# A change to a kernel

A Trainium2 kernel in raw Bass. Each change is traced through the code before it is run; then its result is given, and at the end why.

## The inputs

From the reference program:

~~~python
kernel_name = 'mk_seq_postln_d2_jaxref_r4_3e02f0'
~~~

The reference program's inputs, by name, type and shape:

~~~text
L0_attn_sequence: float32 [1, 4096, 256]
L0_attn_A: float32 [256, 16]
L0_attn_W_B: float32 [16, 256]
L0_attn_b_B: float32 [16]
L0_attn_W_C: float32 [16, 256]
L0_attn_b_C: float32 [16]
L0_attn_W_Delta: float32 [1, 256]
L0_attn_b_Delta: float32 [1]
L0_attn_bias_Delta: float32 [1]
L0_ffn_Wr: float32 [256, 32]
L0_ffn_br: float32 [32]
L0_ffn_Wg_s: float32 [256, 128]
L0_ffn_bg_s: float32 [128]
L0_ffn_Wu_s: float32 [256, 128]
L0_ffn_bu_s: float32 [128]
L0_ffn_Wd_s: float32 [128, 256]
L0_ffn_bd_s: float32 [256]
L0_ffn_Wg: float32 [32, 256, 128]
L0_ffn_bg: float32 [32, 128]
L0_ffn_Wu: float32 [32, 256, 128]
L0_ffn_bu: float32 [32, 128]
L0_ffn_Wd: float32 [32, 128, 256]
L0_ffn_bd: float32 [32, 256]
L1_attn_in_proj_w: float32 [1024, 256]
L1_attn_conv_w: float32 [512, 4]
L1_attn_conv_b: float32 [512]
L1_attn_x_proj_w: float32 [96, 512]
L1_attn_dt_proj_w: float32 [512, 64]
L1_attn_dt_proj_b: float32 [512]
L1_attn_A_log: float32 [512, 16]
L1_attn_D_param: float32 [512]
L1_attn_out_proj_w: float32 [256, 512]
L1_ffn_Wm: float32 [256, 256]
L1_ffn_bm: float32 [256]
L1_ffn_expert_emb: float32 [32, 16]
L1_ffn_W1: float32 [16, 32, 128]
L1_ffn_b1: float32 [16, 128]
L1_ffn_W2: float32 [16, 128, 32]
L1_ffn_b2: float32 [16, 32]
L1_ffn_Wo: float32 [256, 256]
L1_ffn_bo: float32 [256]
~~~

## The kernel

This version passes the check below. Parts that the changes do not touch are left out, as marked.

~~~python
from contextlib import ExitStack
import concourse.bass as bass
from concourse import mybir
ALU = mybir.AluOpType
ACT = mybir.ActivationFunctionType
F32 = mybir.dt.float32
AX_X = mybir.AxisListType.X
P = 128
CH = 512
N_STATE = 16
DPT = P // N_STATE
QUAD = 32
NQ = P // QUAD
KPQ = QUAD // DPT
TPB = NQ * KPQ
EPS = 1e-5
class Norm:
# ... lines 18 to 35 left out
    def mean(self, pe, c, bank):
        pe.wait_ge(self.z_ready, c * 2 + 2 + self.FREE)
        self.nc.tensor.matmul(bank, self.avg, self.z[:, 0], start=True, stop=False)
        self.nc.tensor.matmul(bank, self.avg, self.z[:, 1], start=False,
                              stop=True).then_inc(self.mean_ready, 1)
# ... lines 41 to 54 left out
    def deviation(self, act, c, bank):
# ... lines 56 to 59 left out
        self.nc.scalar.activation(self.rstd[:], self.rstd[:], ACT.Exp, scale=-0.5).then_inc(self.rstd_ready, 1)
    def scale(self, dve, c):
# ... lines 62 to 67 left out
def over_chunks(eng, n_chunks, chunk):
    for c in range(n_chunks):
        chunk(c, c % 2, first=(c == 0), last=(c == n_chunks - 1))
def layer0(nc, xT, k, wa, wb, next_weights):
    T = xT.shape[2]
    NCH = T // CH
    NT = 2 * TPB
# ... lines 75 to 78 left out
    REP, AB, HR, HC, RING = 2, 4, 4, 8, 3
# ... lines 80 to 82 left out
    assert E1 == NT + 1 and E1 % RING == 0
    STEPS = E1
    Q_RES1, Q_MEAN_A, Q_CENTRE_A, Q_SQUARE_A, Q_VAR_A, Q_DEV_A, Q_SCALE_A = 3, 5, 6, 7, 8, 9, 11
    Q_LOGITS, Q_KEEP, Q_TURN, Q_AFF, Q_PICK, Q_BACK, Q_WEIGHTS, Q_STORE = 12, 13, 14, 15, 16, 18, 19, 20
# ... lines 87 to 90 left out
    with ExitStack() as ctx:
# ... lines 92 to 100 left out
        w_dram = nc.dram_tensor("ab_w_scratch", (2, E1, CH), F32, kind="Internal").ap()
# ... lines 102 to 104 left out
        a_cols = sb("a_cols", [P, NT])
        inv_a = sb("inv_a", [P, NT])
# ... lines 107 to 112 left out
        step = sb("step", [P, 2, CH])
        e_abs = sb("e_abs", [P, CH])
        err = sb("err", [P, CH])
        decay = sb("decay", [P, AB, CH])
        h = sb("h", [P, HR, CH])
        sel_in = h[:, 0:SEL * P // CH].rearrange("p a b -> p (a b)").rearrange("p (k m) -> p k m", k=SEL)
        carry = sb("carry", [P, NT])
# ... lines 120 to 123 left out
        gu = [sb(f"gu_{n}", [P, RING, GU], F32R) for n in ("high", "low")]
        dn = [sb(f"dn_{n}", [P, RING, D], F32R) for n in ("high", "low")]
        xb = [sb(f"xb_{n}", [P, 2, 2, CH], F32R) for n in ("high", "low")]
        tanh = sb("tanh", [P, CH])
        inner = sb("inner", [P, RING, CH])
        parts = [sb(f"inner_{n}", [P, RING, CH], F32R) for n in ("high", "low")]
# ... lines 130 to 149 left out
        step_part = sem("step_part")
        rep_ready = sem("rep_ready")
        decay_ready = sem("decay_ready")
        v_ready = sem("v_ready")
        drive_ready = sem("drive_ready")
        h_ready = sem("h_ready")
# ... lines 156 to 195 left out
        def below(c, limit):
            return not isinstance(c, int) or c < limit
        def has(i, name):
            if name in ("mean_a", "var_a", "logits", "turn", "back"):
                return below(i, NCH + 1) and not is_int(i, 0)
            if name in ("mean_b", "var_b"):
                return not is_int(i, 0, 1)
            return below(i, NCH - 1)
        def item(i, name):
# ... lines 205 to 219 left out
        def _(sp):
# ... lines 221 to 233 left out
            sp.dma_start(a_cols[:], wa["a_cols"]).then_inc(loaded, 16)
# ... lines 235 to 245 left out
            def store_weights(i, s):
                sp.wait_ge(work_left, item(i, "back") + 1)
# ... lines 248 to 277 left out
            over_chunks(sp, NCH, lambda c, s, first, last: iteration(c, s))
# ... lines 279 to 282 left out
        def _(pe):
            def take_work(i, name):
                pe.wait_ge(work_left, item(i, name))
# ... lines 286 to 292 left out
            def replicate(c, n):
# ... lines 294 to 296 left out
                pe.wait_ge(h_ready, c * NT + n + 1 + AB - REP)
                nc.tensor.matmul(rep_ps[n % REP][:], sel_rep[:, j % 2 * KPQ + kk, :], xa[:, 2 * m + j // 2, :],
                                 start=True, stop=True).then_inc(rep_ready, 1)
            def add_states(c, n):
# ... lines 301 to 303 left out
                pe.wait_ge(hc_ready, c * NT + n + 1 + HR)
# ... lines 305 to 342 left out
            def up(n, g, s):
                slot = (n - OFF) % RING
                if positive(g):
                    pe.wait_ge(inner_ready, g)
                x_of = 1 - s if n >= OFF else s
                for half in range(2):
                    for a, b in PARTS:
                        last = nc.tensor.matmul(up_ps[:], gu[a][:, slot, D + half * P:D + (half + 1) * P],
                                                xb[b][:, x_of, half, :], start=(half == 0 and (a, b) == (0, 0)),
                                                stop=(half == 1 and (a, b) == (1, 0)))
                last.then_inc(up_ready, 1)
            def start_sums(i, c):
                if positive(c):
                    pe.wait_ge(zb_ready, c * 2)
                pe.wait_ge(work_left, item(i, "back") + 1)
# ... lines 358 to 360 left out
            def down(e, g):
# ... lines 362 to 369 left out
            def iteration(i, s):
                for n in range(STEPS):
# ... lines 372 to 374 left out
                    if n + 1 < NT:
                        if below(i, NCH):
                            replicate(i, n + 1)
                    elif n == NT and below(i, NCH - 1):
                        replicate(i + 1, 0)
                    if valid(g):
                        up(n, g, s)
                    if valid(g - LAG):
                        if n - LAG == OFF:
                            start_sums(i, i - 1)
                        down((n - LAG - OFF) % E1, g - LAG)
                    if n % NQ == 2 and n < NT:
                        for t in range(n - 6, n - 2):
                            if t >= 0 and below(i, NCH):
                                add_states(i, t)
                            elif t < 0 and below(i, NCH + 1) and not is_int(i, 0):
                                add_states(i - 1, NT + t)
# ... lines 392 to 428 left out
            over_chunks(pe, NCH, lambda c, s, first, last: iteration(c, s))
# ... lines 430 to 432 left out
        def _(act):
            def spread(c, s, j, use):
# ... lines 435 to 438 left out
                else:
                    nc.scalar.activation(step[:, s, :], work_ps[:], ACT.Relu, bias=step_bias[:]).then_inc(soft, 1)
                    if positive(c):
                        act.wait_ge(step_part, c * 3)
                    nc.scalar.activation(e_abs[:], work_ps[:], ACT.Abs, bias=step_bias[:]).then_inc(work_left, 1)
            def exp_abs(c, use):
                act.wait_ge(work_left, use + 1)
                nc.scalar.activation(e_abs[:], e_abs[:], ACT.Exp, scale=-1.0).then_inc(soft, 1)
                act.wait_ge(soft, c * 5 + 2)
                nc.scalar.activation(err[:], e_abs[:], ACT.Identity, bias=1.0).then_inc(soft, 1)
                act.wait_ge(soft, c * 5 + 3)
                nc.scalar.activation(err[:], err[:], ACT.Identity, bias=-1.0).then_inc(soft, 1)
            def log_step(c):
                act.wait_ge(step_part, c * 3 + 1)
                nc.scalar.activation(e_abs[:], e_abs[:], ACT.Ln, bias=1.0).then_inc(soft, 1)
            def high_a(c, m):
                act.wait_ge(x_loaded, (c * 2 + m + 1) * 32)
# ... lines 456 to 461 stand in the diff
                if positive(g - RING + 1):
                    act.wait_ge(up_ready, g - RING + 1)
                nc.scalar.copy(gu[0][:, slot, :], raw_gu[:, slot, :]).then_inc(gu_high, 1)
            def split_dn(i, n, g):
                slot = (n - OFF) % RING
                act.wait_ge(dn_loaded[slot], turns(i, n) * 16)
                if positive(g - RING + 1):
                    act.wait_ge(down_ready, g - RING + 1)
                nc.scalar.copy(dn[0][:, slot, :], raw_d[:, slot, 0:D]).then_inc(dn_high, 1)
            def activate(i, n, g):
                slot = (n - OFF) % RING
                act.wait_ge(gate_ready, g + 1)
                act.wait_ge(dn_loaded[slot], turns(i, n) * 16)
                nc.scalar.activation(gate_ps[:], gate_ps[:], ACT.Identity, bias=raw_d[:, slot, D:D + 1]
                                     ).then_inc(biased, 1)
                act.wait_ge(biased, g + 1)
                if positive(g):
                    act.wait_ge(prod_ready, g)
                nc.scalar.activation(tanh[:], gate_ps[:], ACT.Tanh, scale=0.5).then_inc(tanh_ready, 1)
            def split_inner(e, g):
                act.wait_ge(inner_ready, g + 1)
                if positive(g - RING + 1):
                    act.wait_ge(down_ready, g - RING + 1)
                nc.scalar.copy(parts[0][:, e % RING, :], inner[:, e % RING, :]).then_inc(in_high, 1)
            def deviation(use, done, c):
                act.wait_ge(work_ready, use + 1)
                nc.scalar.activation(work_ps[:], work_ps[:], ACT.Ln, bias=k["eps"]).then_inc(done, 1)
            def deviation_exp(done, c):
                act.wait_ge(done, c * 2 + 1)
                nc.scalar.activation(work_ps[:], work_ps[:], ACT.Exp, scale=-0.5).then_inc(done, 1)
# ... lines 492 to 503 stand in the diff
                        split_inner((n - 1 - OFF) % E1, g - 1)
                    if valid(g + 2):
                        split_gu(i, n + 2, g + 2)
                    if valid(g):
                        split_dn(i, n, g)
                    if n == 1 and below(i, NCH):
                        high_a(i, 1)
                    if n == Q_SQUARE_A and has(i, "var_a"):
                        act.wait_ge(zca_ready, i * 2)
                        nc.scalar.activation(za[:], zc[:], ACT.Square).then_inc(sqa_ready, 1)
                    if n == Q_DEV_A and has(i, "var_a"):
                        deviation(item(i, "var_a"), deva_ready, i - 1)
                        deviation_exp(deva_ready, i - 1)
                    if n == Q_LOGITS and has(i, "logits"):
# ... lines 518 to 521 left out
                    if n == Q_KEEP and has(i, "logits"):
                        act.wait_ge(work_ready, item(i, "logits") + 1)
# ... lines 524 to 527 left out
                    if n == Q_AFF and has(i, "turn"):
                        act.wait_ge(work_ready, item(i, "turn") + 1)
# ... lines 530 to 533 left out
                    if n == Q_WEIGHTS and has(i, "back"):
                        act.wait_ge(work_ready, item(i, "back") + 1)
                        if not is_int(i, 1):
                            act.wait_ge(down_ready, (i - 2) * E1 + 1)
                        nc.scalar.copy(w_t[:], work_ps[0:E1, :])
                        nc.scalar.activation(w_half[:], work_ps[0:E1, :], ACT.Identity, scale=0.5
                                             ).then_inc(work_left, 1)
                    if has(i, "proj0"):
                        if n in Q_SPREAD:
                            j = Q_SPREAD.index(n)
                            if j == 0:
                                act.wait_ge(hc_ready, i * NT + HR)
                            spread(i + 1, 1 - s, j, item(i, f"proj{j}"))
                        if n == Q_SPREAD[0] + 1:
                            high_a(i + 1, 0)
                        if n == Q_SPREAD[2] + 1:
                            exp_abs(i + 1, item(i, "proj2"))
# ... lines 551 to 556 stand in the diff
                        if has(i, "proj2"):
                            log_step(i + 1)
                        if has(i, "var_b"):
                            deviation_exp(devb_ready, i - 2)
            act.wait_ge(const_ready, CONSTS)
            high_a(0, 0)
            for j in range(3):
# ... lines 564 to 569 stand in the diff
        @block.gpsimd
        def _(pool):
            def find_error(c):
                pool.wait_ge(soft, c * 5 + 4)
                nc.gpsimd.tensor_tensor(err[:], e_abs[:], err[:], ALU.subtract).then_inc(step_part, 1)
            def add_error(c, s):
                pool.wait_ge(step_part, c * 3 + 1)
                nc.gpsimd.tensor_tensor(step[:, s, :], step[:, s, :], err[:], ALU.add).then_inc(step_part, 1)
            def add_log(c, s):
                pool.wait_ge(step_part, c * 3 + 2)
                pool.wait_ge(soft, c * 5 + 5)
                nc.gpsimd.tensor_tensor(step[:, s, :], step[:, s, :], e_abs[:], ALU.add).then_inc(step_part, 1)
            def low_a(c, m):
                pool.wait_ge(xa_high, c * 2 + m + 1)
                rows, of = slice(P // 2, P), slice(2 * m, 2 * m + 2)
# ... lines 585 to 587 left out
            def weigh_state(c, s, n):
                pool.wait_ge(h_ready, c * NT + n + 1 + AB)
                pool.wait_ge(y_ready, c * NT + n + 1)
# ... lines 591 to 607 left out
            def iteration(i, s):
                for n in range(STEPS):
                    g = expert_at(i, n)
                    if n >= 1 and below(i, NCH):
                        weigh_state(i, s, n - 1)
                    if n == 2 and below(i, NCH):
                        pool.wait_ge(hc_ready, i * NT + n + HR)
                        low_a(i, 1)
                    if n == Q_SPREAD[0] + 2 and has(i, "proj0"):
                        pool.wait_ge(hc_ready, i * NT + n + HR)
# ... lines 618 to 640 left out
            over_chunks(pool, NCH, lambda c, s, first, last: iteration(c, s))
# ... lines 642 to 644 left out
        def _(dve):
            def scaled_input(c, s, n):
                if n == 0:
                    dve.wait_ge(work_left, 1 if is_int(c, 0) else item(c - 1, "proj0") + 1)
                dve.wait_ge(rep_ready, c * NT + n + 1)
# ... lines 650 to 652 left out
            def driving(c, n):
                dve.wait_ge(v_ready, c * NT + n + 1)
                dve.wait_ge(decay_ready, c * NT + n + 1)
                nc.vector.scalar_tensor_tensor(out=rep_ps[n % REP][:], in0=decay[:, n % AB, :], scalar=-1.0,
                                               in1=rep_ps[n % REP][:], op0=ALU.add, op1=ALU.mult
                                               ).then_inc(drive_ready, 1)
            def scan(c, n):
                dve.wait_ge(drive_ready, c * NT + n + 1)
                dve.wait_ge(hc_ready, c * NT + n + 1)
                if n % NQ == 0:
                    dve.wait_ge(carry_ready, c * (NT // NQ) + n // NQ + 1)
                nc.vector.tensor_tensor_scan(out=h[:, n % HR, :], data0=decay[:, n % AB, :],
                                             data1=rep_ps[n % REP][:], initial=carry[:, n:n + 1],
                                             op0=ALU.mult, op1=ALU.add).then_inc(h_ready, 1)
            def keep_last_states(c, n):
                dve.wait_ge(h_ready, c * NT + n + NQ + AB)
                nc.vector.reduce_max(carry[:, n:n + NQ], h[:, n % HR:n % HR + NQ, CH - 1:CH], axis=AX_X
                                     ).then_inc(carry_ready, 1)
            def residual_a(c, m):
                dve.wait_ge(y_ready, c * NT + TPB * (m + 1) + HC)
# ... lines 673 to 697 left out
            def scale(c, done):
# ... lines 699 to 701 left out
            def pick(i):
                c = i - 1
                dve.wait_ge(work_left, item(i, "turn") + 1)
# ... lines 705 to 723 left out
            def iteration(i, s):
                for n in range(STEPS):
                    g = expert_at(i, n)
                    tile = n < NT and below(i, NCH)
# ... lines 728 to 741 left out
                    if n == Q_SCALE_A and has(i, "var_a"):
                        dve.wait_ge(deva_ready, i * 2)
                        scale(i - 1, xa_done)
                        dve.wait_ge(xa_done, i * 2)
                        dve.sem_inc(work_left, 1)
                    if n == Q_PICK and has(i, "turn"):
                        pick(i)
                    if n == Q_PICK + 1 and has(i, "turn"):
                        share(i)
                    if n == Q_RES0 and below(i, NCH):
                        if not is_int(i, 0):
                            dve.wait_ge(work_ready, item(i, "var_a") + 1)
# ... lines 754 to 758 left out
                    if n == Q_SCALE_B and has(i, "var_b"):
                        dve.wait_ge(devb_ready, (i - 1) * 2)
                        scale(i - 2, xb_done)
                        dve.wait_ge(xb_done, (i - 1) * 2)
                        dve.sem_inc(work_left, 1)
            def centre_a(i):
                dve.wait_ge(work_ready, item(i, "mean_a") + 1)
# ... lines 766 to 770 left out
            def centre_b(i):
                dve.wait_ge(work_ready, item(i, "mean_b") + 1)
                if below(i, NCH + 1):
# ... lines 774 to 780 left out
            nc.vector.reciprocal(inv_a[:], a_cols[:]).then_inc(const_ready, 1)
# ... lines 782 to 786 left out
            dve.sem_inc(h_ready, AB)
            dve.sem_inc(carry_ready, NT // NQ)
            over_chunks(dve, NCH, lambda c, s, first, last: iteration(c, s))
            iteration(NCH, 0)
            iteration(NCH + 1, 1)
class ScanWeights:
    LOADS = 7 * 16
    def __init__(self, nc, ctx, w):
        D, DI = 2 * P, w["out_w"].shape[0]
        NM, RANK = DI // P, w["dt_w"].shape[0]
# ... lines 797 to 804 left out
        a_cols = sb("a_cols", [P, N_STATE * NM])
        self.w, self.loaded = w, ctx.enter_context(nc.semaphore("c_loaded"))
        self.all = in_w, x_w, dt_w, out_w, conv_w, vecs, a_cols, self.loaded
    def load(self, sp):
        w = self.w
        in_w, x_w, dt_w, out_w, conv_w, vecs, a_cols, loaded = self.all
# ... lines 811 to 816 left out
        sp.dma_start(a_cols[:], w["a_log_cols"]).then_inc(loaded, 16)
def layer1_scan(nc, xT, k, w, weights):
    T = xT.shape[2]
    NCH = T // CH
    DI = w["out_w"].shape[0]
    NM = DI // P
# ... lines 823 to 825 left out
    PAIR = 2
    PAIRS = NM // PAIR
    NU = N_STATE * PAIRS
    NT = NU * PAIR
    DEC, HR, HC, BC, BR = 8, 4, 4, 4, 2
    BLO = P - 2 * N_STATE
    F32R = mybir.dt.float32r
    with ExitStack() as ctx:
# ... lines 834 to 841 left out
        c_dram = nc.dram_tensor("c_c_scratch", (2, N_STATE, CH), F32, kind="Internal").ap()
        in_w, x_w, dt_w, out_w, conv_w, vecs, a_cols, loaded = weights.all
# ... lines 844 to 855 left out
        decay = sb("decay", [P, DEC, CH])
        h = sb("h", [P, HR, PAIR, CH])
        hc = sb("hc", [P, HC, PAIR, CH])
        carry = sb("carry", [P, NT])
# ... lines 860 to 882 left out
        decay_ready = sem("decay_ready")
        v_ready = sem("v_ready")
        h_ready = sem("h_ready")
# ... lines 886 to 907 left out
        def _(sp):
# ... lines 909 to 919 left out
            def chunk(c, s, first, last):
# ... lines 921 to 927 left out
        def _(pe):
            def project_x(r, m):
                if m == 0:
                    if is_int(r, 1):
                        pe.wait_ge(dtp_left, NM)
                    elif not is_int(r, 0):
                        pe.wait_ge(gp_left, (r - 1) * NM)
                elif m == 1:
# ... lines 936 to 966 left out
            def project_dt(r, m):
                if m == 0:
                    pe.wait_ge(xd_left, r * 2 + 2)
                elif m == 1:
# ... lines 971 to 979 left out
            def project_gate(c, m, first, last):
# ... lines 981 to 983 left out
                elif m == 1:
                    if not first:
# ... lines 986 to 994 left out
            def project_out(c, half, ms, last):
                if half == 0 and ms[0] == 0:
                    if last:
                        pe.wait_ge(gp_left, (c + 1) * NM)
                    else:
                        pe.wait_ge(cv_left, (c + 2) * NM + 3)
                if half == 1 and ms[0] == 0:
                    pe.wait_ge(z_ready, c * 2 + 1)
                for m in ms:
                    if half == 0 and m % PAIR == 0:
                        pe.wait_ge(gated, c * PAIRS + m // PAIR + 1)
                    done = nc.tensor.matmul(bank_a[:], out_w[:, m, half * P:(half + 1) * P], gate[:, m, :],
                                            start=(m == 0), stop=(m == NM - 1))
                if ms[-1] == NM - 1:
                    done.then_inc(out_ready, 1)
            def mean(c, last):
                pe.wait_ge(z_ready, c * 2 + 2)
                if not last:
                    pe.wait_ge(dtp_left, (c + 2) * NM + 3)
                elif not is_int(c, 0):
                    pe.wait_ge(scaled, c * 2)
                nc.tensor.matmul(bank_b[:], k["avg"], z[:, 0], start=True, stop=False)
                nc.tensor.matmul(bank_b[:], k["avg"], z[:, 1], start=False, stop=True).then_inc(mean_ready, 1)
# ... lines 1018 to 1023 left out
            def spread_b(c, s, q):
                if q == 0:
                    pe.wait_ge(b_low, c + 1)
                if not (is_int(c, 0) and q < BR):
                    pe.wait_ge(v_ready, c * NT + (q - BR + 1) * PAIR)
# ... lines 1029 to 1039 left out
            def chunk(c, s, first, last):
                r, t = c + 1, 1 - s
                for q in range(NU):
                    if q + 1 < NU:
                        spread_b(c, s, q + 1)
                    elif not last:
# ... lines 1046 to 1048 left out
                    elif q < 2 and not first:
                        add_states(c - 1, NU + q - 2)
                    if not last:
                        if q < 4:
                            project_x(r, q)
                        elif q < 12:
                            convolve(r, (q - 4) // 2, ((0, 1), (2, 3))[q % 2])
                        elif q in (14, 15):
                            project_u(r, t, ((0, 1), (2, 3))[q % 2])
                        elif 18 <= q < 22:
                            project_dt(r, q - 18)
                    if not first:
                        if q in (12, 13):
                            project_out(c - 1, 0, ((0, 1), (2, 3))[q % 2], last)
                        elif q in (16, 17):
                            project_out(c - 1, 1, ((0, 1), (2, 3))[q % 2], last)
                        elif q == 22:
                            mean(c - 1, last)
                        elif q == 26:
                            variance(c - 1)
                    if q in (23, 24, 25, 27):
                        project_gate(c, (23, 24, 25, 27).index(q), first, last)
# ... lines 1071 to 1086 left out
            project_out(NCH - 1, 0, (0, 1, 2, 3), True)
            project_out(NCH - 1, 1, (0, 1, 2, 3), True)
            mean(NCH - 1, True)
            variance(NCH - 1, end=True)
        @block.scalar
        def _(act):
# ... lines 1093 to 1122 left out
            def exp_abs(r, s):
                act.wait_ge(dtp_left, (r + 1) * NM)
                nc.scalar.activation(e[:], e[:], ACT.Exp, scale=-1.0).then_inc(w_ready, PAIRS)
# ... lines 1126 to 1132 left out
            def first_exp_abs(pair):
                ms = slice(pair * PAIR, (pair + 1) * PAIR)
                act.wait_ge(dtp_left, (pair + 1) * PAIR)
                nc.scalar.activation(e[:, ms], e[:, ms], ACT.Exp, scale=-1.0).then_inc(w_ready, 1)
# ... lines 1137 to 1155 left out
            def deviation(c):
# ... lines 1157 to 1159 left out
                nc.scalar.activation(bank_b[:], bank_b[:], ACT.Exp, scale=-0.5).then_inc(rstd_ready, 1)
            def keep_last_states(c, q):
                act.wait_ge(h_ready, c * NT + (q + 1) * PAIR + DEC)
                nc.scalar.copy(carry[:, q * PAIR:(q + 1) * PAIR], h[:, q % HR, :, CH - 1]).then_inc(carry_ready, 1)
            def chunk(c, s, first, last):
                r, t = c + 1, 1 - s
                for q in range(NU):
# ... lines 1167 to 1169 left out
                    for i in (q * PAIR, q * PAIR + 1):
                        m = pair * PAIR + i % PAIR
                        act.wait_ge(h_ready, c * NT + i + 1)
                        nc.scalar.activation(decay[:, i % DEC, :], dt[:, s, m, :], ACT.Exp,
                                             scale=a_cols[:, n * NM + m:n * NM + m + 1]).then_inc(decay_ready, 1)
                    if q >= HR:
                        keep_last_states(c, q - HR)
                    elif not first:
                        keep_last_states(c - 1, NU - HR + q)
                    if q == 0 and not first:
                        leave_gate(c - 1, 3)
                        activate_gate(c - 1)
                    if first and q == 2:
                        first_exp_abs(1)
                    if first and q == 8:
                        first_log(1)
                    if not last:
                        if 5 <= q < 9:
                            leave_x(r, q - 5)
                        elif q in (10, 12, 14, 16):
                            leave_conv(r, t, (q - 10) // 2)
                        elif q == 17:
                            keep_halo(r)
                            activate_u(r, t)
                        elif q == 20:
                            leave_x_dbl(r, t)
                        elif 23 <= q < 27:
# ... lines 1197 to 1199 left out
                    if q == 28 and not first:
# ... lines 1201 to 1205 left out
                    if q == 31 and not first:
                        deviation(c - 1)
            act.wait_ge(loaded, LOADS)
            nc.scalar.activation(a_cols[:], a_cols[:], ACT.Exp).then_inc(a_exp, 1)
# ... lines 1210 to 1229 left out
        def _(pool):
# ... lines 1231 to 1260 left out
            def chunk(c, s, first, last):
                r, t = c + 1, 1 - s
                for q in range(NU):
                    pool.wait_ge(c_loaded[q % BC], (c * (NU // BC) + q // BC + 1) * 16)
                    pool.wait_ge(h_ready, c * NT + (q + 1) * PAIR + DEC)
# ... lines 1266 to 1269 left out
                    if q in (4, 6) and not first:
                        apply_gate(c - 1, t, (q - 4) // 2)
                    if first and q == 3:
                        log_error(0, 0, 1)
                    if first and q == 6:
# ... lines 1275 to 1297 left out
        def _(dve):
            def product(c, s, q):
                pair, n = q // N_STATE, q % N_STATE
                if n == 0:
                    dve.wait_ge(dtu_ready, c * PAIRS + pair + 1)
                dve.wait_ge(b_ready, c * NU + q + 1)
                for m in range(PAIR):
                    dve.wait_ge(h_ready, c * NT + q * PAIR + m + 1 + DEC - PAIR)
                    nc.vector.tensor_tensor(v_ps[m][:], dtu[:, s, pair * PAIR + m, :], b_ps[q % BR][:],
                                            ALU.mult).then_inc(v_ready, 1)
            def scan(c, q, m):
                i = q * PAIR + m
                dve.wait_ge(v_ready, c * NT + i + 1)
                dve.wait_ge(decay_ready, c * NT + i + 1)
# ... lines 1312 to 1314 left out
                nc.vector.tensor_tensor_scan(out=h[:, q % HR, m, :], data0=decay[:, i % DEC, :],
                                             data1=v_ps[m][:], initial=carry[:, i:i + 1],
                                             op0=ALU.mult, op1=ALU.add).then_inc(h_ready, 1)
# ... lines 1318 to 1348 left out
            def scale(c):
# ... lines 1350 to 1353 left out
            def chunk(c, s, first, last):
                for q in range(NU):
                    product(c, s, q)
# ... lines 1357 to 1359 left out
                    if not first:
# ... lines 1361 to 1368 left out
                        if q == 30:
                            scale(c - 1)
# ... lines 1371 to 1386 left out
            nc.vector.tensor_scalar(a_cols[:], a_cols[:], -1.0, None, ALU.mult).then_inc(const_ready, 1)
            dve.wait_ge(const_ready, CONSTS)
            dve.sem_inc(h_ready, DEC)
# ... lines 1390 to 1395 left out
            centre(NCH - 1)
            scale(NCH - 1)
def layer1_experts(nc, xT, k, w):
    T = xT.shape[2]
    NCH = T // CH
    BPC = CH // P
    HEADS, DH, E, INNER = 8, 32, w["w1"].shape[1], w["w1"].shape[2]
    assert DH == QUAD and INNER == P and HEADS * DH == 2 * P and HEADS * E == P
    F32R = mybir.dt.float32r
    GROUPS = 2
    HPG = HEADS // GROUPS
    NU = E * GROUPS
    NADD = NU - GROUPS
    HM, UP, EO, PR, WR = 8, 3, 2, 4, 8
# ... lines 1410 to 1420 stand in the diff
            if u in U_HEADS:
                yield from (("item", c + 1, HEAD0 + 2 * (u - U_HEADS[0]) + j) for j in range(2))
# ... lines 1423 to 1434 stand in the diff
            ring_uses += pair_uses(c, u)
    ring_uses += [("down", NCH - 1, NU - 2), ("down", NCH - 1, NU - 1), ("var", NCH - 2, 0)]
    ring_uses += [("out", NCH - 1, 0), ("out", NCH - 1, 1), ("mean", NCH - 1, 0), ("var", NCH - 1, 0)]
    number = {use: i for i, use in enumerate(ring_uses)}
    assert len(number) == len(ring_uses)
    with ExitStack() as ctx:
        def is_int(c, *values):
            return isinstance(c, int) and c in values
        def sb(name, shape, dt=F32):
            return ctx.enter_context(nc.sbuf_tensor("d_" + name, shape, dt))
        def sem(name):
            return ctx.enter_context(nc.semaphore("d_" + name))
        up_ps = [ctx.enter_context(nc.psum_tensor(f"d_up{i}", [P, 2, CH], F32)) for i in range(UP)]
        ring = [ctx.enter_context(nc.psum_tensor(f"d_ring{i}", [P, CH], F32)) for i in range(2)]
        w_dram = nc.dram_tensor("d_w_scratch", (2, GROUPS, HPG, E, CH), F32, kind="Internal").ap()
# ... lines 1450 to 1457 left out
        heads_b = sb("heads_b", [P, GROUPS])
        sel_raw = sb("sel_raw", [P, HPG, 2, P])
        sel = sb("sel", [P, HPG, 2, P], F32R)
        parts = sb("parts", [P, GROUPS, 2, CH], F32R)
# ... lines 1462 to 1474 left out
        acc = sb("acc", [P, 2, GROUPS, CH])
# ... lines 1476 to 1500 left out
        def bank(kind, c, i=0):
            return ring[number[kind, c, i] % 2]
# ... lines 1503 to 1505 left out
        def _(sp):
# ... lines 1507 to 1520 left out
            def spread(c, s, q):
# ... lines 1522 to 1525 left out
                src = w_dram[s, q % GROUPS, :, q // GROUPS, :].unsqueeze(1).broadcast_to([HPG, DH, CH])
                sp.dma_start(w_rep[:, q % WR], src).then_inc(w_loaded[q % WR], 16)
            def chunk(c, s, first, last):
# ... lines 1529 to 1543 left out
        def _(pe):
            def take(kind, c, i=0):
                at = number[kind, c, i]
                if at >= 2:
                    kind, c, i = ring_uses[at - 2]
                    if kind == "down":
                        pe.wait_ge(prod_ready, c * NU + i + 1 + EO)
                    elif kind == "out":
                        pe.wait_ge(norm.z_ready, c * 2 + i + 1 + norm.FREE)
                    elif kind == "mean":
                        pe.wait_ge(norm.zc_ready, c * 2 + 2)
                    elif kind == "var":
                        pe.wait_ge(norm.log_ready, c + 1)
                    elif i < HEAD0:
                        pe.wait_ge(low_ready, c * GROUPS + i + 1)
                    elif i < LOGITS:
                        pe.wait_ge(head_ready, c * HEADS + i - HEAD0 + 1)
                    elif i == LOGITS:
                        pe.wait_ge(logit_kept, c + 1)
                    elif i == TURN:
# ... lines 1564 to 1566 left out
            def product(c, s, i):
                take("item", c, i)
                work_ps = bank("item", c, i)
                if HEAD0 <= i < LOGITS:
                    pe.wait_ge(high_ready, c * GROUPS + (i - HEAD0) // HPG + 1)
                    pe.wait_ge(low_ready, c * GROUPS + (i - HEAD0) // HPG + 1)
                elif i == LOGITS:
                    pe.wait_ge(head_ready, (c + 1) * HEADS)
                if i < HEAD0:
                    for half in range(2):
                        last = nc.tensor.matmul(work_ps[:], heads_w[:, half, i * P:(i + 1) * P],
                                                xT[:, half, bass.ts(c, CH)],
                                                start=(half == 0), stop=(half == 1))
                elif i < LOGITS:
                    g, j = (i - HEAD0) // HPG, (i - HEAD0) % HPG
                    for part in range(2):
                        last = nc.tensor.matmul(work_ps[:], sel[:, j, part, :], parts[:, g, part, :],
                                                start=(part == 0), stop=(part == 1))
                elif i == LOGITS:
                    for g in range(HEADS):
                        last = nc.tensor.matmul(work_ps[:], emb[:, g, :], heads[:, s, g, :],
                                                start=(g == 0), stop=(g == HEADS - 1))
                elif i == TURN:
                    pe.wait_ge(logit_kept, c + 1)
                    for b in range(BPC):
                        last = nc.tensor.transpose(work_ps[:, b * P:(b + 1) * P], logit[:, b * P:(b + 1) * P],
                                                   k["ident"])
                else:
                    pe.wait_ge(route, (c + 1) * ROUTE)
                    for b in range(BPC):
                        last = nc.tensor.transpose(
                            work_ps[:, b * P:(b + 1) * P],
                            probs[:, b * HEADS:(b + 1) * HEADS, :].rearrange("p g e -> p (g e)"), k["ident"])
                last.then_inc(work_ready, 1)
            def up(c, s, q, r):
                e, g = q // GROUPS, q % GROUPS
                if q == 0 and r == 0:
                    pe.wait_ge(head_ready, (c + 1) * HEADS)
                pe.wait_ge(gelu_ready, c * 2 * NU + 2 * q + r + 1)
                for j in range(2):
                    last = nc.tensor.matmul(up_ps[(2 * q + r + c * 2 * NU) % UP][:, j, :], w1[:, e, :], heads[:, s, g * HPG + 2 * r + j, :],
                                            start=True, stop=True)
                last.then_inc(up_ready, 1)
            def down(c, q):
                e = q // GROUPS
                take("down", c, q)
                pe.wait_ge(gelu_ready, c * 2 * NU + 2 * q + 2 + UP)
                for j in range(HPG):
                    last = nc.tensor.matmul(bank("down", c, q)[j * DH:(j + 1) * DH, :], w2[:, e, :],
                                            hmid[:, (2 * q + j // 2) % HM, j % 2, :], start=True, stop=True)
                last.then_inc(down_ready, 1)
            def project_out(c, s, half):
                take("out", c, half)
                pe.wait_ge(add_ready, (c + 1) * NADD)
                for g in range(GROUPS):
                    last = nc.tensor.matmul(bank("out", c, half)[:], out_w[:, g, half * P:(half + 1) * P], acc[:, s, g, :],
                                            start=(g == 0), stop=(g == GROUPS - 1))
                last.then_inc(out_ready, 1)
            def mean(c):
                take("mean", c)
                norm.mean(pe, c, bank("mean", c)[:])
# ... lines 1628 to 1638 stand in the diff
                        if q >= 0:
# ... lines 1640 to 1664 stand in the diff
            pe.wait_ge(heads_loaded, 3 * 16)
            for i in range(ITEMS):
                if i == HEAD0:
                    pe.wait_ge(sel_ready, 1)
                if i == LOGITS:
                    pe.wait_ge(split_ready, NSPLIT)
                    pe.wait_ge(emb_ready, 3 * HEADS)
                product(0, 0, i)
            over_chunks(pe, NCH, chunk)
            down(NCH - 1, NU - 2)
            down(NCH - 1, NU - 1)
            variance(NCH - 2)
            project_out(NCH - 1, 1, 0)
            project_out(NCH - 1, 1, 1)
            mean(NCH - 1)
            variance(NCH - 1)
        @block.scalar
        def _(act):
            def high(c, g):
                act.wait_ge(work_ready, c * ITEMS + g + 1)
                nc.scalar.activation(parts[:, g, 0, :], bank("item", c, g)[:], ACT.Identity, bias=heads_b[:, g:g + 1]
                                     ).then_inc(high_ready, 1)
            def keep_logits(c):
                act.wait_ge(work_ready, c * ITEMS + LOGITS + 1)
                nc.scalar.copy(logit[:], bank("item", c, LOGITS)[:]).then_inc(logit_kept, 1)
            def exp(c):
                act.wait_ge(route, c * ROUTE + 2)
                nc.scalar.activation(probs[:], probs[:], ACT.Exp).then_inc(exp_ready, 1)
            def keep_weights(c):
                act.wait_ge(work_ready, (c + 1) * ITEMS)
                act.wait_ge(w_stored, c * 16)
                nc.scalar.copy(w_t[:], bank("item", c, BACK)[:]).then_inc(wt_ready, 1)
            def chunk(c, s, first, last):
                for q in range(NU):
                    e = q // GROUPS
                    for r in range(2):
                        act.wait_ge(up_ready, c * 2 * NU + 2 * q + r + 1)
                        if r == 0:
                            act.wait_ge(down_ready, c * NU + q + 1)
# ... lines 1704 to 1709 stand in the diff
                    if q == Q_EXP:
                        if not is_int(c, 0, 1):
                            norm.deviation(act, c - 2, bank("var", c - 2)[:])
# ... lines 1713 to 1724 stand in the diff
            for g in range(GROUPS):
                high(0, g)
            act.wait_ge(loaded, LOADS)
            keep_logits(0)
            exp(0)
            keep_weights(0)
            over_chunks(act, NCH, chunk)
            norm.deviation(act, NCH - 2, bank("var", NCH - 2)[:])
            norm.square(act, NCH - 1)
            norm.deviation(act, NCH - 1, bank("var", NCH - 1)[:])
        @block.gpsimd
        def _(pool):
            def chunk(c, s, first, last):
                for q in range(GROUPS, NU):
                    g = q % GROUPS
                    pool.wait_ge(prod_ready, c * NU + q + 1 + EO)
                    if q >= 2 * GROUPS:
                        pool.wait_ge(add_ready, c * NADD + q - 2 * GROUPS + 1)
# ... lines 1743 to 1746 left out
        def _(dve):
            def low(c, g):
                dve.wait_ge(high_ready, c * GROUPS + g + 1)
                nc.vector.scalar_tensor_tensor(out=parts[:, g, 1, :], in0=bank("item", c, g)[:], scalar=heads_b[:, g:g + 1],
                                               in1=parts[:, g, 0, :].bitcast(F32),
                                               op0=ALU.add, op1=ALU.subtract).then_inc(low_ready, 1)
            def keep_head(c, s, i):
                dve.wait_ge(work_ready, c * ITEMS + HEAD0 + i + 1)
                nc.vector.tensor_copy(heads[:, s, i, :], bank("item", c, HEAD0 + i)[:]).then_inc(head_ready, 1)
            def per_head(a):
                return a.unsqueeze(2).broadcast_to([P, BPC * HEADS, E])
            def step(c, n, ins):
                ins.then_inc(route, 1)
                dve.wait_ge(route, c * ROUTE + n)
            def route_max(c):
                dve.wait_ge(work_ready, c * ITEMS + TURN + 1)
                turned = bank("item", c, TURN)[:].rearrange("p (g e) -> p g e", e=E)
                step(c, 1, nc.vector.reduce_max(stat[:], turned, axis=AX_X))
                step(c, 2, nc.vector.tensor_tensor(probs[:], turned, per_head(stat[:]), ALU.subtract))
            def route_pick(c, n):
                if n == 0:
                    dve.wait_ge(exp_ready, c + 1)
                    step(c, 3, nc.vector.reduce_sum(stat[:], probs[:], axis=AX_X))
                    step(c, 4, nc.vector.reciprocal(stat[:], stat[:]))
                elif n == 1:
                    step(c, 5, nc.vector.tensor_tensor(probs[:], probs[:], per_head(stat[:]), ALU.mult))
                elif n == 2:
                    step(c, 6, nc.vector.tensor_tensor(
                        key[:], probs[:], order[:].unsqueeze(1).broadcast_to([P, BPC * HEADS, E]), ALU.mult))
                elif n == 3:
                    step(c, 7, nc.vector.reduce_max(stat[:], key[:], axis=AX_X))
                elif n == 4:
                    step(c, 8, nc.vector.tensor_tensor(mask[:], key[:], per_head(stat[:]), ALU.is_lt))
                    step(c, 9, nc.vector.tensor_tensor(mask[:], mask[:], key[:], ALU.mult))
                elif n == 5:
                    step(c, 10, nc.vector.reduce_max(stat[:], mask[:], axis=AX_X))
                else:
                    nc.vector.tensor_tensor(mask[:], key[:], per_head(stat[:]), ALU.is_ge).then_inc(picked, 1)
                    dve.wait_ge(picked, c + 1)
                    step(c, 11, nc.vector.tensor_tensor(probs[:], probs[:], mask[:], ALU.mult))
            def weigh(c, s, q):
                e, g = q // GROUPS, q % GROUPS
                dve.wait_ge(w_loaded[q % WR], (c * (NU // WR) + q // WR + 1) * 16)
                dve.wait_ge(down_ready, c * NU + q + 1 + HM // 2)
                if q < GROUPS:
                    out = acc[:, s, g, :]
                else:
                    dve.wait_ge(add_ready, c * NADD + max(q - PR - GROUPS + 1, 0))
                    out = prod[:, q % PR, :]
                nc.vector.scalar_tensor_tensor(out=out, in0=bank("down", c, q)[:], scalar=b2[:, e:e + 1],
                                               in1=w_rep[:, q % WR, :], op0=ALU.add, op1=ALU.mult
                                               ).then_inc(prod_ready, 1)
            def residual(c, half):
                dve.wait_ge(out_ready, c * 2 + half + 1)
# ... lines 1801 to 1807 stand in the diff
                                low(c + 1, u - U_HALF[0])
                            if u in U_HEADS:
                                keep_head(c + 1, 1 - s, 2 * (u - U_HEADS[0]))
                                keep_head(c + 1, 1 - s, 2 * (u - U_HEADS[0]) + 1)
                            if u == U_TURN:
                                route_max(c + 1)
                        if not first:
                            if u == U_OUT:
                                residual(c - 1, 0)
                                residual(c - 1, 1)
                            if u == U_MEAN:
                                norm.centre(dve, c - 1, bank("mean", c - 1)[:])
                    if q >= 1:
                        weigh(c, s, q - 1)
                    if q == Q_SCALE and c >= 2:
                        norm.scale(dve, c - 2)
                    if not last and Q_PICK <= q < Q_PICK + PICKS:
                        route_pick(c + 1, q - Q_PICK)
            def split_weights(n):
# ... lines 1827 to 1830 left out
                elif n == 1:
# ... lines 1832 to 1834 left out
                elif n < 4:
# ... lines 1836 to 1865 left out
            norm.scale(dve, NCH - 2)
            residual(NCH - 1, 0)
            residual(NCH - 1, 1)
            norm.centre(dve, NCH - 1, bank("mean", NCH - 1)[:])
            norm.scale(dve, NCH - 1)
def build(nc, d, T):
    with ExitStack() as ctx:
# ... lines 1873 to 1878 left out
        loaded = ctx.enter_context(nc.semaphore("x_loaded"))
# ... lines 1880 to 1906 left out
def kernel(**inputs):
    import numpy as np
    import concourse.bacc as bacc
    from concourse.bass_utils import run_bass_kernel_spmd
# ... lines 1911 to 1967 left out
    d = {n: nc.dram_tensor("in_" + n, a.shape, mybir.dt.from_np(a.dtype), kind="ExternalInput").ap()
         for n, a in arrays.items()}
    d["out"] = nc.dram_tensor("out_0", (D, T), F32, kind="ExternalOutput").ap()
# ... lines 1971 to 1973 left out
~~~

## The check

Each version is built for the chip and then run in the instruction-level simulator with its race detector on. The run must end, and the outputs must be finite and agree with the reference within bounds. A version can fail by a data race, a semaphore race, a deadlock, NaN or inf, wrong values, a read of memory that it has not written, or a refusal by the build. The simulator fills memory that was never written with NaN and refuses most reads of bytes that still belong to an earlier tile.

## Change 1, to the kernel above

~~~diff
--- before.py
+++ after.py
@@ -456,6 +456,12 @@
                 if positive(c):
                     act.wait_ge(rep_ready, (c - 1) * NT + TPB * (m + 1))
                 nc.scalar.copy(xa[:, 2 * m:2 * m + 2, :], raw_x[:]).then_inc(xa_high, 1)
+            def decay_of(c, s, n):
+                if n == 0:
+                    act.wait_ge(step_part, c * 3 + 3)
+                act.wait_ge(h_ready, c * NT + n + 1)
+                nc.scalar.activation(decay[:, n % AB, :], step[:, s, :], ACT.Exp,
+                                     scale=a_cols[:, n:n + 1]).then_inc(decay_ready, 1)
             def split_gu(i, n, g):
                 slot = (n - OFF) % RING
                 act.wait_ge(gu_loaded[slot], turns(i, n) * 16)
@@ -492,12 +498,8 @@
             def iteration(i, s):
                 for n in range(STEPS):
                     g = expert_at(i, n)
-                    if n < NT and below(i, NCH):
-                        if n == 0:
-                            act.wait_ge(step_part, i * 3 + 3)
-                        act.wait_ge(h_ready, i * NT + n + 1)
-                        nc.scalar.activation(decay[:, n % AB, :], step[:, s, :], ACT.Exp,
-                                             scale=a_cols[:, n:n + 1]).then_inc(decay_ready, 1)
+                    if n + 1 < NT and below(i, NCH):
+                        decay_of(i, s, n + 1)
                     if valid(g):
                         activate(i, n, g)
                     if valid(g - 1):
@@ -551,6 +553,8 @@
                     if n == Q_SQUARE_B and has(i, "var_b"):
                         act.wait_ge(zcb_ready, (i - 1) * 2)
                         nc.scalar.activation(zb[:], zc[:], ACT.Square).then_inc(sqb_ready, 1)
+                    if n == NT and below(i, NCH - 1):
+                        decay_of(i + 1, 1 - s, 0)
                     if n == Q_LOG:
                         if has(i, "var_b"):
                             deviation(item(i, "var_b"), devb_ready, i - 2)
@@ -564,6 +568,7 @@
                 spread(0, 0, j, j)
             exp_abs(0, 2)
             log_step(0)
+            decay_of(0, 0, 0)
             over_chunks(act, NCH, lambda c, s, first, last: iteration(c, s))
             iteration(NCH, 0)
             iteration(NCH + 1, 1)
@@ -1410,11 +1415,9 @@
     PAIRS = NU // 2
     HEAD0, LOGITS, TURN, BACK = GROUPS, GROUPS + HEADS, GROUPS + HEADS + 1, GROUPS + HEADS + 2
     ITEMS = BACK + 1
-    U_HALF, U_HEADS, U_LOGITS, U_TURN, U_VAR, U_OUT, U_MEAN, U_BACK = (0, 1), (2, 3, 4, 5), 6, 7, 8, 9, 10, 13
-    Q_SCALE, Q_EXP, Q_PICK, Q_SQUARE = 20, 17, 18, 23
-    def pair_uses(c, u):
-        if u > 0 or c > 0:
-            yield from (("down", c if u > 0 else c - 1, (2 * u - 2 + j) % NU) for j in range(2))
+    U_HALF, U_HEADS, U_LOGITS, U_TURN, U_VAR, U_OUT, U_MEAN, U_BACK = (1, 2), (3, 4, 5, 6), 7, 8, 8, 9, 10, 13
+    Q_SCALE, Q_EXP, Q_PICK, Q_SQUARE = 18, 17, 18, 23
+    def small(c, u):
         if c + 1 < NCH:
             if u in U_HALF:
                 yield "item", c + 1, u - U_HALF[0]
@@ -1423,12 +1426,16 @@
             for at, i in ((U_LOGITS, LOGITS), (U_TURN, TURN), (U_BACK, BACK)):
                 if u == at:
                     yield "item", c + 1, i
-        if u == U_VAR and c >= 2:
-            yield "var", c - 2, 0
         if u == U_OUT and c >= 1:
             yield from (("out", c - 1, half) for half in range(2))
         if u == U_MEAN and c >= 1:
             yield "mean", c - 1, 0
+    def pair_uses(c, u):
+        yield from small(c, u)
+        if u > 0 or c > 0:
+            yield from (("down", c if u > 0 else c - 1, (2 * u - 2 + j) % NU) for j in range(2))
+        if u == U_VAR and c >= 2:
+            yield "var", c - 2, 0
     ring_uses = [("item", 0, i) for i in range(ITEMS)]
     for c in range(NCH):
         for u in range(PAIRS):
@@ -1628,11 +1635,23 @@
             def variance(c):
                 take("var", c)
                 norm.variance(pe, c, bank("var", c)[:])
+            def small_product(s, kind, c, i):
+                if kind == "item":
+                    product(c, s, i)
+                elif kind == "out":
+                    project_out(c, s, i)
+                else:
+                    mean(c)
             def chunk(c, s, first, last):
                 for u in range(PAIRS):
-                    for r in range(2):
-                        up(c, s, 2 * u, r)
+                    between = list(small(c, u))
+                    up(c, s, 2 * u, 0)
+                    up(c, s, 2 * u, 1)
+                    if len(between) >= 1:
+                        small_product(1 - s, *between[0])
                     up(c, s, 2 * u + 1, 0)
+                    if len(between) == 2:
+                        small_product(1 - s, *between[1])
                     if u != U_OUT:
                         up(c, s, 2 * u + 1, 1)
                     for q in (2 * u - 2, 2 * u - 1):
@@ -1640,25 +1659,8 @@
                             down(c, q)
                         elif not first:
                             down(c - 1, NU + q)
-                    if not last:
-                        if u in U_HALF:
-                            product(c + 1, 1 - s, u - U_HALF[0])
-                        if u in U_HEADS:
-                            product(c + 1, 1 - s, HEAD0 + 2 * (u - U_HEADS[0]))
-                            product(c + 1, 1 - s, HEAD0 + 2 * (u - U_HEADS[0]) + 1)
-                        if u == U_LOGITS:
-                            product(c + 1, 1 - s, LOGITS)
-                        if u == U_TURN:
-                            product(c + 1, 1 - s, TURN)
-                        if u == U_BACK:
-                            product(c + 1, 1 - s, BACK)
                     if u == U_VAR and c >= 2:
                         variance(c - 2)
-                    if u == U_OUT and not first:
-                        project_out(c - 1, 1 - s, 0)
-                        project_out(c - 1, 1 - s, 1)
-                    if u == U_MEAN and not first:
-                        mean(c - 1)
                     if u == U_OUT:
                         up(c, s, 2 * u + 1, 1)
             pe.sem_inc(down_ready, HM // 2)
@@ -1704,6 +1706,10 @@
                         nc.scalar.activation(hmid[:, (2 * q + r) % HM],
                                              up_ps[(2 * q + r + c * 2 * NU) % UP][:], ACT.Gelu,
                                              bias=b1[:, e:e + 1]).then_inc(gelu_ready, 1)
+                        if r == 0 and not last:
+                            for g in range(GROUPS):
+                                if q == 2 * U_HALF[g]:
+                                    high(c + 1, g)
                     if not first:
                         if q == Q_SQUARE:
                             norm.square(act, c - 1)
@@ -1713,12 +1719,9 @@
                         if not last:
                             exp(c + 1)
                     if not last:
-                        for g in range(GROUPS):
-                            if q == 2 * U_HALF[g] + 1:
-                                high(c + 1, g)
-                        if q == 2 * U_LOGITS + 1:
+                        if q == 2 * U_LOGITS:
                             keep_logits(c + 1)
-                        if q == 2 * U_BACK + 1:
+                        if q == 2 * U_BACK:
                             keep_weights(c + 1)
             act.wait_ge(heads_loaded, 3 * 16)
             act.sem_inc(gelu_ready, UP)
@@ -1801,7 +1804,7 @@
                 norm.add_residual(dve, c, half, bank("out", c, half)[:], out_b[:, half:half + 1])
             def chunk(c, s, first, last):
                 for q in range(NU + 1):
-                    u = q // 2
+                    u = (q + 1) // 2
                     if q % 2 == 1:
                         if not last:
                             if u in U_HALF:
~~~

### Trace

1. Hunks in order.
 - Layer 0 ACT: `decay_of(c, s, n)` holds the old decay code; it touches `decay`, `step`, `a_cols`, `step_part`, `h_ready`, `decay_ready`.
 - Iteration step n now issues decay n+1.
 - At `n == NT`, decay 0 of the next chunk is issued, by a line that stands above the `Q_LOG` block. The prologue gains `decay_of(0, 0, 0)`.
 - Experts: new `U_*` and `Q_SCALE`; `small()` precedes the downs in `ring_uses`.
 - PE: small products sit between the `up` calls.
 - ACT: `high`, `keep_logits` and `keep_weights` move. DVE: `u = (q + 1) // 2`.

2. Constants. DPT=8, NQ=4, KPQ=4, TPB=16, NT=32, E1=STEPS=33, so n runs 0..32 and `n == NT` is the last step. Experts: E=16, NU=32, PAIRS=16, UP=3, ring of 2 banks.

3. Is the `decay` slot free one step earlier? DVE starts with `sem_inc(h_ready, AB)`, AB=4. `act.wait_ge(h_ready, c * NT + n + 1)` for n=4 asks for 5, so scan 0 is done. Its `driving` read precedes that scan through `drive_ready`. For n=0 of chunk 1 the value is 33: 29 scans, so scan 28, the last user of slot 0, is done. Each decay is issued once: 0 in the prologue or at step 32, and 1..31 at steps 0..30. The order of `decay_ready` increments is unchanged, and the slot is guarded.

4. Are operands ready? `decay_of(i + 1, 1 - s, 0)` reads `step[:, 1 - s]` after `step_part >= (i+1)*3 + 3`, which is `add_log`'s increment. The first call follows `log_step(0)` directly, where the old one also stood. `spread(i + 1, ...)` writes the other half from the one chunk i reads. The data is ordered.

5. Can the early decay block ACT? Step n now needs scan n-3. `scan` needs decay n-3, issued at step n-4, and `hc_ready`, whose offset HR asks for the weighing four tiles back. The expert operands of step n-1 that DVE may want were issued in ACT's step n-1. The DVE interleaving is left out, but no printed wait closes a cycle.

6. At step 32 the wait needs `add_log(i+1)`, which needs `soft >= (i+1)*5 + 5` from `log_step(i + 1)` at `Q_LOG`. The decay stands above that block. With Q_LOG=32 ACT would wait for its own later instruction; with any smaller value the log is already issued. The definition of `Q_LOG` is left out, as is the pool's place for `add_log`. The printed text only gives that DVE's `Q_SCALE_B` consumes `devb_ready` within 32 steps. This stays a residual risk, not a finding.

7. Ring order against PE. `small(c, u)` then two downs then var is the yield order. PE issues `between[0]`, `between[1]`, downs, `variance`. Counts of small: u=1,2: 1; 3..6: 2; 7: 1; 8: 1; 9: 2; 10: 1; 13: 1. None exceeds 2, so none is dropped. `small_product(1 - s, *between[0])` gives `product(c+1, 1-s, i)`, `project_out(c-1, 1-s, half)` and `mean(c-1)`, the old arguments. The tail still matches its appended list.

8. DVE order: odd q=2u-1 consumes small(u), then `weigh(2u-2)`, then at 2u `weigh(2u-1)`. This is exactly the ring order. u=0 is never visited on DVE, but `U_HALF` begins at 1. q=31 gives u=16, with no work.

9. First trip, c=0. Uses are items 0..12, half0 (13), down0 (14), down1 (15), half1 (16). half0 waits for TURN of chunk 0; down0 for BACK (`wt_ready`); down1 for half0 through `low_ready`. ACT's `high` runs at q=2 after r=0: gelu (2,0) needs up(2,0), which PE issues before the product. up(2,1) needs gelu index 2, that is (1,0). DVE's `low` at q=1 waits `high_ready`, then weighs down0. No cycle. The ACT and DVE reads of the bank are ordered by `high_ready`.

10. Heads, u=3: head0 waits down2's predecessor pair in the ring, at most `weigh(3)`, done at q=4; down4 and down5 wait `head_ready`, which DVE raises at q=5 before `weigh(4)`. At u=7, LOGITS needs all eight heads, the last kept at q=11. `keep_logits` runs after gelus 28 and 29; both ups precede the product, and gelu (14,r) needs down10 from pair 6. down13 then gets `logit_kept`.

11. u=8: TURN is consumed by `route_max` at q=15 before `weigh(14)`; down15 follows. var(c-2) takes down14's bank after its weigh. u=9: out0 waits down15, weighed at q=16; out1 waits `log_ready` from ACT q=17. That ACT step needs up(17,1) from pair 8 and down13, while up(19,0) needs only gelu index 35, (17,1), which precedes the deviation. Does ACT need out1 first? No: its deviation needs only the variance product already issued.

12. DVE does residual at q=17, `scale(c-2)` at 18 and centre at 19. Formerly 19, 20, 21: the same relative order over `z`, `zc` and rstd. Scale waits on ACT q=17, which needs nothing from DVE past q=16. Mean at u=10 takes the bank of down16, weighed at q=17; down19 waits `zc_ready` from q=19.

13. BACK at u=13 waits for the full `route`. Picks run at q=18..24; q=24 first weighs 23, and down23 is in pair 12, before BACK. `keep_weights` at q=26 has up(26,0) and up(26,1) ahead of BACK, and down25 waits `wt_ready`. It closes.

14. Overwrites: `high` writes `parts` after `work_ready` of the new half product. The Trainium skill's TensorE page says matmuls start and complete in program order, so earlier head products have finished reading. `heads[:, 1 - s]` is likewise behind chunk c-1's `up` reads. In the last chunk no items exist, and the `not last` conditions agree on all engines.

15. Weighing: ring numbering, PE issue order and consumer order agree, and no printed cycle or unordered access appears. The riskiest new access is decay 0 read ahead of the chunk, closed by `act.wait_ge(step_part, c * 3 + 3)` provided `Q_LOG` is below 32; otherwise a deadlock would come first. The forecast is a pass.

Verdict before the run: it passes the check (chance of passing: 79 in 100).

### Result

The version passed the check. It also gave the right result on a Trainium2 chip.

## Why change 1 passed

A near version deadlocked:

~~~text
DeadlockException: Deadlock detected!
simulate(): machine quiescent with 21 timeline(s) still parked — deadlock:
  Core 0: PE waits for DVE, DVE waits for PE.
  Core 0: PE is stuck at I-32550 (Matmult, kernel.py:1604): d_route (Sem211) is 21 and must be >= 22. DVE I-38220 (TensorTensor, kernel.py:1789) would add 1, but comes 3 instructions after I-38216, where DVE is stuck; 66 more instructions would add to it.
  Core 0: DVE is stuck at I-38216 (EventSemaphore, just before kernel.py:1799): d_down_ready (Sem227) is 28 and must be >= 29. PE I-32565 (Matmult, 
~~~

From that version to this one:

~~~diff
--- before.py
+++ after.py
@@ -1417,5 +1417,5 @@
     ITEMS = BACK + 1
     U_HALF, U_HEADS, U_LOGITS, U_TURN, U_VAR, U_OUT, U_MEAN, U_BACK = (1, 2), (3, 4, 5, 6), 7, 8, 8, 9, 10, 13
-    Q_SCALE, Q_EXP, Q_PICK, Q_SQUARE = 18, 17, 19, 23
+    Q_SCALE, Q_EXP, Q_PICK, Q_SQUARE = 18, 17, 18, 23
     def small(c, u):
         if c + 1 < NCH:
~~~

The place where the near version stopped is BACK of the next chunk in PE pair 13. It now stands between the `up` calls, ahead of downs 24 and 25, and waits `pe.wait_ge(route, (c + 1) * ROUTE)`, which is 22 for chunk 1. DVE raises the last step inside `route_pick(c + 1, q - Q_PICK)`.

With `Q_PICK` 18 the seventh pick runs at q=24, after `weigh(23)`. down23 belongs to pair 12, ahead of BACK, so the pick can finish.

The near version had `Q_PICK` 19. Its last pick ran at q=25, behind `weigh(24)`. That weigh waits `c * NU + q + 1 + HM // 2`, which is 29 in chunk 0: exactly the message's `d_down_ready` 28, must be >= 29. down24 follows BACK on PE, and PE sits at `d_route` 21, must be >= 22. The one number that differs closes or opens this cycle.

The rule comes from the code and the message: an engine's queue cannot pass its own unmet wait, so the product placed before down24 may depend on nothing that DVE does after `weigh(24)`. Elsewhere PE issue order, `ring_uses` and the consumers keep one ring order. The early decays keep `act.wait_ge(h_ready, c * NT + n + 1)`.

The trace in hindsight. The forecast was right. Step 13 decided it: picks at q=18..24, q=24 weighs 23, and down23 precedes BACK. It did not state that this margin is one q.

Step 10 is false in "head0 waits down2's predecessor pair": uses run down2 (17), down3 (18), head0 (19), so head0 waits for down2 itself, and head1 for down3. Step 6 is false in "within 32 steps": `STEPS` is 33.

Steps 5 and 6 rested on left-out lines. The pass settles that the cycle feared for `Q_LOG` = 32 does not occur, so `Q_LOG` is likely below 32; its value is not printed.

To carry over. When a product is moved ahead of the downs in PE's order, find the last DVE instruction it waits for and check that every weigh queued before that instruction uses a down issued before the product; here one step of `Q_PICK` decides it.
